# A change to a kernel

A Trainium2 kernel in raw Bass. Each change is traced through the code before it is run; then its result is given, and at the end why.

## The inputs

From the reference program:

~~~python
kernel_name = 'mk_decoder_postln_d1_seqx_r4_fa65c1'
~~~

The reference program's inputs, by name, type and shape:

~~~text
x: float32 [4, 1024, 256]
ctx_1024: float32 [4, 64, 256]
L0_attn_w_in: float32 [768, 256]
L0_attn_b_in: float32 [768]
L0_attn_conv_w: float32 [768, 3]
L0_attn_conv_b: float32 [768]
L0_attn_w1: float32 [64, 33]
L0_attn_b1: float32 [64]
L0_attn_w2: float32 [512, 64]
L0_attn_b2: float32 [512]
L0_attn_filt_bias: float32 [2, 256]
L0_attn_filt_decay: float32 [2, 256]
L0_attn_w_out: float32 [256, 256]
L0_attn_b_out: float32 [256]
L0_xattn_W_q: float32 [256, 256]
L0_xattn_b_q: float32 [256]
L0_xattn_W_k: float32 [256, 256]
L0_xattn_b_k: float32 [256]
L0_xattn_W_v: float32 [256, 256]
L0_xattn_b_v: float32 [256]
L0_xattn_W_out: float32 [256, 256]
L0_xattn_b_out: float32 [256]
L0_ffn_w_gate: float32 [1024, 256]
L0_ffn_w_up: float32 [1024, 256]
L0_ffn_w_down: float32 [256, 1024]
~~~

## The kernel

This version passes the check below. Parts that the changes do not touch are left out, as marked.

~~~python
from contextlib import ExitStack
import numpy as np
import concourse.bass as bass
from concourse import mybir
from concourse.alu_op_type import AluOpType as ALU
ACT = mybir.ActivationFunctionType
AX = mybir.AxisListType
F32 = mybir.dt.float32
F32R = mybir.dt.float32r
BF16 = mybir.dt.bfloat16
NB = 4
L = 1024
D = 256
KB = 1024
BASE = 16512
MAGIC = 1.5 * 2 ** 23
BEFORE = ((128, 0, 896), (32, 896, 96), (1, 992, 31))
AFTER = ((0, 128, 896), (896, 32, 96), (992, 1, 31))
class Count:
    def __init__(self, sem, step):
        self.sem, self.step, self.n = sem, step, 0
class Lane:
    def __init__(self, clocks, lag):
        self.items, self.met, self.clock, self.clocks, self.lag, self.table = [], {}, 0.0, clocks, lag, None
    def wait(self, points):
        for c, n in points:
            self.clock = max(self.clock, self.clocks[c, n])
            if self.met.get(c, 0) < n:
                self.met[c] = n
                self.items.append((None, c, n))
    def do(self, span, count, call, *args, **kw):
        self.items.append(((call, args, kw), count, 0))
        self.clock += span
        if count:
            count.n += count.step
            self.clocks[count, count.n] = self.clock + self.lag
            return count, count.n
    def emit(self, engine):
        for what, c, n in self.items:
            if what is None:
                engine.wait_ge(c.sem, n)
            else:
                call, args, kw = what
                ins = call(*args, **kw)
                if c is not None:
                    ins.then_inc(c.sem, c.step)
class Slots:
    def __init__(self, places):
        self.places, self.done = list(places), [()] * len(places)
    def next(self, clocks):
        free = [k for k, d in enumerate(self.done) if d is not None]
        return min(free, key=lambda k: max((clocks[p] for p in self.done[k]), default=0), default=None)
    def take(self, k):
        self.done[k] = None
        return k, self.places[k]
    def free(self, k, *points):
        self.done[k] = points
    def add(self, place, *points):
        self.places.append(place)
        self.done.append(points)
# ... lines 61 to 84 left out
        _, i, at, k = best
# ... lines 86 to 94 left out
def in_order(a):
    return np.ascontiguousarray(np.swapaxes(a.reshape(*a.shape[:-1], 32, 4, 8), -1, -3).reshape(a.shape))
def tables():
# ... lines 98 to 135 left out
    sums = np.zeros((128, 4, 32))
    again = np.zeros((4, 32, 4, 4, 2, 16))
# ... lines 138 to 146 left out
    def f(x, *s):
        return np.ascontiguousarray(x.reshape(*s).astype(np.float32))
    return {"f1": f(f1, 128, 256), "f2": f(f2, 128, 4096), "f3": f(f3, 128, 128), "f4": f(f4, 128, 2048),
            "pe_t": f(pe_t, 34, L), "neg_t": f(neg_t, 128, 8), "ident": np.eye(128, dtype=np.float32),
            "sums": f(sums, 128, 128), "again": f(again, 128, 512), "own": f(np.concatenate([-own8, own2], 1), 128, 10), "sel": f(sel, 128, 1024)[96:112].copy()}
def mm(n):
    return max(n, 128) / 600
def mmr(n):
    return max(n, 256) / 2400
def dv(n):
    return 0.065 + 0.00104 * n
def dv2(n):
    return 0.065 + 0.00052 * n
def ac(n, aps=0):
    return 0.08 + 0.093 * aps + 0.00084 * n
def po(n):
    return 0.15 + 0.0021 * n
def po1(n):
    return 0.3 + 0.00084 * n
def decoder(nc, A, out):
    ctx = ExitStack()
    with ctx:
        def at(name, shape, kb, dt=F32):
            return nc.alloc_sbuf_tensor_at(name, shape, dt, offset=BASE + int(kb * KB))
        counts, named, clocks = {}, {}, {}
        def C(name, step=1):
            if name not in counts:
                counts[name] = Count(ctx.enter_context(nc.semaphore(name)), step)
            return counts[name]
        pe, act, dve, pool = (Lane(clocks, lag) for lag in (0.2, 0.17, 0.15, 0.07))
        sp = Lane(clocks, 2.2)
        TE, SC, VE, GP, SY = nc.tensor, nc.scalar, nc.vector, nc.gpsimd, nc.sync
        def dma(name, dst, src):
            dst, src = (a.bitcast(F32) if a.dtype == F32R else a for a in (dst, src))
            return sp.do(0.63, C(name, 16), SY.dma_start, dst, src)
        T = at("T", [128, 32, 128], 0)
        YR = at("YR", [128, 32, 128], 16)
        kbuf = at("kbuf", [128, 2, 4, 256], 32)
        Y = at("Y", [128, 2, 2, 1024], 40)
        V = at("V", [128, 256, 8], 56)
        X0 = at("X0", [128, 256, 8], 64)
        X1 = at("X1", [128, 2, 1024], 72)
        xT = at("xT", [128, 2, 1024], 80)
        ct = at("ct", [128, 2, 1024], 88)
        v2 = at("v2", [128, 2, 512], 96)
        xr = at("xr", [128, 2, 4, 256], 100)
        H = at("H", [128, 2, 2, 2048], 108)
        xa012 = at("xa012", [128, 3, 8, 256], 140)
        win = at("win", [128, 2, 768], 164)
        wout = at("wout", [128, 2, 256], 170)
        f1 = at("f1", [128, 4, 64], 172)
        f2 = at("f2", [128, 32, 128], 173)
        f3 = at("f3", [128, 128], 189)
        f4 = at("f4", [128, 2, 32, 32], 189.5)
        ident = at("ident", [128, 128], 197.5)
        bout = at("bout", [128, 256], 198)
        small = at("small", [128, 128], 199)
        convp = small[:, 0:30].rearrange("p (m k) -> p m k", k=5)
# ... lines 205 to 211 left out
        sinT = at("sinT", [65, 1024], 44)
        w2a = at("w2a", [65, 512], 48)
        efd = at("efd", [128, 512], 50)
        fb = at("fb", [128, 512], 52)
        dec = at("dec", [128, 2, 512], 32)
        hd = at("hd", [128, 2, 512], 36)
        Vh = at("Vh", [128, 2, 256, 8], 140)
        u = at("u", [64, 1024], 156)
        q = at("q", [64, 1024], 160)
        xa3 = at("xa3", [128, 8, 256], 16)
        identb = at("identb", [128, 128], 199.5, BF16)
        ones = at("ones", [128, 128], 206)
        small2 = at("small2", [128, 256], 206.5)
        bq, bk, own, wsum, ws, wrs = (small2[:, a:b] for a, b in ((0, 2), (2, 4), (4, 14), (14, 17), (17, 20), (20, 23)))
        sm = small2[:, 24:104].rearrange("p (r n) -> p r n", r=2)
        gate_w = at("gate_w", [128, 2, 1024], 108, BF16)
        up_w = at("up_w", [128, 2, 1024], 112, BF16)
        down_w = at("down_w", [128, 8, 256], 116, BF16)
        wt = at("wt", [128, 2048], 64)
# ... lines 231 to 236 left out
        bv = at("bv", [128, 256], 169)
        kT = at("kT", [128, 2, 256], 204)
        kown = at("kown", [128, 2, 4, 2, 64], 56)
        khi = at("khi", [128, 2, 4, 2, 64], 60, F32R)
        klo = at("klo", [128, 2, 4, 2, 64], 120, F32R)
        sel = at("sel", [128, 1024], 200)
        kst = at("kst", [128, 4, 8, 128], 173, F32R)
        kmax = at("kmax", [128, 4, 2, 8, 64], 124, F32R)
        vb = at("vb", [128, 4, 8, 32], 32)
        sums = at("sums", [128, 4, 32], 105)
        again = at("again", [128, 4, 128], 105.5)
        mT = at("mT", [16, 512], 36.5, F32R)
        nm = at("nm", [128, 4, 16], 38.5)
        fsm = at("fsm", [128, 2, 64], 38.75)
        xaT = at("xaT", [128, 2, 2, 512], 40)
        qhi = at("qhi", [128, 2, 2, 512], 48, F32R)
        qlo = at("qlo", [128, 2, 2, 512], 24, F32R)
        qst = at("qst", [128, 2, 4, 512], 0, F32R)
        pr = [at("pr0", [128, 4, 512], 56), at("pr1", [128, 4, 512], 84)]
        cT = at("cT", [128, 2, 2, 512], 96)
        rden = at("rden", [128, 2, 128], 104)
        gb = at("gb", [128, 2, 1024], 64)
        hb = at("hb", [128, 3, 1024], 72)
        xqm = at("xqm", [128, 4, 256], 92)
        xqb = at("xqb", [128, 4, 256], 189.5, BF16)
        xqT = at("xqT", [128, 2, 2, 512], 191.5, BF16)
        hq = [at("hq0", [128, 1024], 195.5, BF16), at("hq1", [128, 1024], 120, BF16)]
        hT = at("hT", [128, 2, 8, 128], 200, BF16)
        ps = ctx.enter_context(nc.psum_tensor("ps", [128, 8, 512], F32))
        psC, psP, psS = Slots([0, 2]), Slots([4]), Slots([6, 7])
        kring, Yring, ctring, xring = Slots([0, 1]), Slots([0, 1]), Slots([0, 1]), Slots([0, 1])
        def xa(b, h):
            return xa012[:, b, 4 * h:4 * h + 4, :] if b < 3 else xa3[:, 4 * h:4 * h + 4, :]
        xT_d = A["xT"].rearrange("(k p) t -> p k t", p=128)
        x_d = A["x"].rearrange("b (n s k) d -> b s n k d", s=4, k=8)
        o_d = out.rearrange("b (n s k) d -> b s n k d", s=4, k=8)
        def halves(name):
            return A[name].rearrange("(k p) c -> p k c", p=128)
        def spread(name, n):
            return A[name].to_broadcast([128, n])
        def loads():
            yield sp, (), None
            dma("ld_win", convp, A["convp"].rearrange("p (m k) -> p m k", k=5))
            named["win"] = [dma("ld_win", win[:], halves("w_inT"))]
            named["xT 0"] = [dma("ld_xT", xT[:], xT_d[:, :, 0:L])]
            dma("ld_filt", w1a[:], A["w1a"])
            dma("ld_filt", peT[:], A["pe_t"])
            dma("ld_filt", efd[:], spread("fd", 512))
            dma("ld_filt", negt, A["neg_t"])
            dma("ld_filt", fb[:], spread("fb", 512))
            named["filt"] = [dma("ld_filt", w2a[:], A["w2a"])]
            dma("ld_f1", ident[:], A["ident"])
            named["f1"] = [dma("ld_f1", f1[:], A["f1"].rearrange("p (s m) -> p s m", s=4))]
            named["f2"] = [dma("ld_f2", f2[:], A["f2"].rearrange("p (j m) -> p j m", j=32))]
            dma("ld_f4", f3[:], A["f3"])
            dma("ld_f4", wout[:], halves("w_outT"))
            dma("ld_f4", bout[:], spread("b_out", 256))
            named["f4"] = [dma("ld_f4", f4[:], A["f4"].rearrange("p (g n m) -> p g n m", g=2, n=32))]
        def conv_constants():
# ... lines 296 to 303 left out
            dve.do(0.07, n, VE.scalar_tensor_tensor, edge[:, :, 1], w2, -1.0, b_in, ALU.mult, ALU.mult)
            t = dve.do(0.07, n, VE.tensor_tensor, cw3, w0, w1, ALU.add)
            dve.wait([t])
            t = dve.do(0.07, n, VE.tensor_tensor, cw3, cw3, w2, ALU.add)
            dve.wait([t])
            t = dve.do(0.07, n, VE.tensor_tensor, cw3, cw3, b_in, ALU.mult)
            dve.wait([t])
            named["conv constants"] = [dve.do(0.07, n, VE.tensor_tensor, cbias, cw3, c_b, ALU.add)]
        def step1(src, dst, *ready, dst_free=()):
            for c in range(4):
                k, b = yield pe, ("f1", *ready), psC
# ... lines 315 to 319 left out
                yield dve, (t, *dst_free), None
                o = dst[:, :, 32 * c:32 * c + 32].rearrange("p (s k) c -> p c s k", s=4)
                i = ps[:, b:b + 2, :].rearrange("p b (s c k) -> p c (b s) k", s=2, k=8)
                t1 = dve.do(dv(1024), C("dve_t1"), VE.transpose, o, i)
                psC.free(k, t1)
            return t1, t
        def step2(src, b, c):
            for jh in range(2):
                for ri in range(2):
                    for jp in range(2):
                        j = jp * 16 + 2 * c + jh
                        o = ps[64 * jp:64 * jp + 64, b, ri * 256 + jh * 128:ri * 256 + jh * 128 + 128]
                        t = pe.do(0.13, C("pe_s2") if (jh, ri, jp) == (1, 1, 1) else None, TE.matmul, o,
                                  f2[:, j, 64 * ri:64 * ri + 64], src[:, j, :], start=True, stop=True)
            return t
        def taps():
            k, b = yield pe, ("filt",), psS
            k2, b2 = yield pe, (), psS
# ... lines 338 to 362 left out
            for kk in range(8):
# ... lines 364 to 367 left out
                kh, hh = yield dve, (t, t_dec), hring
                t = dve.do(dv(512), n, VE.tensor_tensor, hd[:, hh, :], ps[:, b, :], dec[:, d, :], ALU.mult)
                psS.free(k, t)
                dring.free(kd, t)
                yield pool, (t,), None
                t = pool.do(po(512), C("pool_flt"), GP.tensor_tensor, Vh[:, :, :, kk], hd[:, hh, :].rearrange("p (o c) -> p o c", o=2),
                            fb[:].rearrange("p (o c) -> p o c", o=2), ALU.add)
                hring.free(kh, t)
            named["taps"] = [t]
        def filter_spectrum(o, dst):
            t1, _ = yield from step1(Vh[:, o], dst, "taps")
            for c in range(8):
                if c % 2 == 0:
# ... lines 381 to 383 left out
                b = b0 + c % 2
                t = step2(dst, b, c)
                yield act, (t,), None
                t_h = act.do(ac(512), C("act_h"), SC.copy, H[:, o, :, 256 * c:256 * c + 256], ps[:, b, :].rearrange("p (r n) -> p r n", r=2))
                if c % 2:
                    psC.free(k, t_h)
            named[f"filter {o}"] = [t_h]
        def order(turns, b, o):
            t1, t_v = yield from step1(V, T, *((f"v rows {b}", f"filter {o}") if o == 0 else (f"gate {b}",)))
            if o == 1:
                named[f"V read {b}"] = [t_v]
            free_yr = f"YR read {b} {o - 1}" if o else f"YR read {b - 1} 1"
            y_in = []
            for c in range(8):
                if c % 2 == 0:
# ... lines 399 to 401 left out
                bk = b0 + c % 2
                t = step2(T, bk, c)
                kk, ks = yield dve, (t, f"filter {o}"), kring
                i = ps[:, bk, :].rearrange("p (r n) -> p r n", r=2)
                for w in range(2):
                    h = H[:, o, w, 256 * c:256 * c + 256].unsqueeze(1).to_broadcast([128, 2, 256])
                    t_k = dve.do(dv(512), C("dve_prod") if w else None, VE.tensor_tensor, kbuf[:, ks, 2 * w:2 * w + 2, :], i, h, ALU.mult)
                if c % 2:
                    psC.free(k, t_k)
                n = 256 * (c % 4)
                if c % 4 == 0:
                    ky, ys = yield pool, (t_k,), Yring
                else:
                    yield pool, (t_k,), None
                pool.do(po(256), None, GP.tensor_tensor, Y[:, ys, 0, n:n + 256], kbuf[:, ks, 0, :], kbuf[:, ks, 3, :], ALU.subtract)
                t_y = pool.do(po(256), C("pool_y"), GP.tensor_tensor, Y[:, ys, 1, n:n + 256], kbuf[:, ks, 2, :], kbuf[:, ks, 1, :], ALU.add)
                kring.free(kk, t_y)
                if c % 2 == 1:
                    n = 512 * (c % 4 // 2)
                    yield sp, (t_y, free_yr), None
                    for jp in range(2):
                        for ri in range(2):
                            j = 16 * jp + 2 * c - 2
                            t_d = dma(f"ld_y{c // 2}", YR[64 * ri:64 * ri + 64, j:j + 4, :],
                                      Y[64 * jp:64 * jp + 64, ys, ri, n:n + 512].rearrange("p (j c) -> p j c", j=4))
                    y_in.append(t_d)
                    if c % 4 == 3:
                        Yring.free(ky, *y_in[-2:])
            named[f"S2 read {b} {o}"], named[f"product {b} {o}"] = [t], [t_k, t_y]
            for c in range(4):
                k, bk = yield pe, ("f4", *y_in), psC
                for e in range(2):
                    n = 32 * c + 16 * e
                    t = pe.do(mm(512), C("pe_s3") if e else None, TE.matmul, ps[:, bk + e, :], f3[:], YR[:, :, n:n + 16], start=True, stop=True)
                yield dve, (t,), None
                for e in range(2):
                    n = 32 * c + 16 * e
                    t3 = dve.do(dv(512), C("dve_t3"), VE.transpose, T[:, :, n:n + 16].rearrange("p n c -> p c n"),
                                ps[:, bk + e, :].rearrange("p (j c) -> p c j", j=32))
                psC.free(k, t3)
            named[f"YR read {b} {o}"] = [t]
            for h in range(2):
                if o:
                    kc, c = yield act, (), ctring
                    y = ct[:, c, :].rearrange("p (g k c) -> p g k c", g=2, k=4)
                    y_out = []
                k, b0 = yield pe, (t3,), psC
                for g in range(2):
# ... lines 450 to 457 left out
                    if o == 0:
                        yield dve, (t, f"x0 rows {b}"), None
                        cs, ks = slice(128 * g, 128 * g + 128), slice(4 * h, 4 * h + 4)
                        t_g = dve.do(dv(512), C("dve_g1"), VE.tensor_tensor, V[:, cs, ks], ps[:, bk, :].rearrange("p (k c) -> p c k", k=4),
                                     X0[:, cs, ks], ALU.mult)
                    else:
# ... lines 464 to 467 left out
                if o:
                    streams.append((turns["tail"], tail(b, h, kc, y, y_out)))
            if o == 0:
                named[f"gate {b}"] = [t_g]
            else:
                named[f"T read {b}"] = [t]
                if b == NB - 1:
                    for place in (0, 1):
                        psS.add(place, t_g)
                    psP.add(2, t_g)
        tails = {}
        named["YR read -1 1"] = []
        def chain(turns):
            yield from taps()
            yield from filter_spectrum(0, T)
            yield from filter_spectrum(1, YR)
            for b in range(NB):
                for o in range(2):
                    yield from order(turns, b, o)
        def projections(turns):
            for b in range(NB):
                for m in range(6):
                    k, p = yield pe, (f"xT {b}", "win"), psP
                    for h in range(2):
                        for i in range(2):
                            if h + i:
                                yield pe, (), None
                            t = pe.do(mm(512), C("pe_in") if h * i else None, TE.matmul, ps[:, p + h, :], win[:, i, 128 * m:128 * m + 128],
                                      xT[:, i, 512 * h:512 * h + 512], start=i == 0, stop=i == 1)
                    streams.append((turns["conv"], convolved(b, m, k, p, t)))
                if b + 1 < NB:
                    yield sp, (t,), None
                    named[f"xT {b + 1}"] = [dma("ld_xT", xT[:], xT_d[:, :, (b + 1) * L:(b + 2) * L])]
            named["xT read"] = [t]
        def convolved(b, m, k, p, t):
            src = ps[:, p:p + 2, :].rearrange("p b n -> p (b n)")
            if m < 4:
                kc, c = yield act, (t, "conv constants"), ctring
                dst = ct[:, c, :]
            else:
                yield act, (t, "conv constants", *((f"X1 read {b - 1}",) if b else ())), None
                dst = X1[:, m - 4, :]
            t = act.do(ac(1024, 2), C("act_cv"), SC.activation, dst[:, 0:1024], src, ACT.Identity, bias=cbias[:, m:m + 1], scale=convp[:, m, 1:2])
            yield dve, (t,), None
            t = dve.do(0.07, C("dve_cv"), VE.tensor_tensor, dst[:, 0:1024:1023], dst[:, 0:1024:1023], edge[:, m, :], ALU.add)
            for tap, spans in ((0, BEFORE), (2, AFTER)):
                t_a = t
                for d0, s0, n in spans:
                    yield dve, (t_a,), None
                    t = dve.do(dv(n) + 0.06, C("dve_cv"), VE.scalar_tensor_tensor, dst[:, d0:d0 + n], src[:, s0:s0 + n], convp[:, m, tap:tap + 1],
                               dst[:, d0:d0 + n], ALU.mult, ALU.add)
            psP.free(k, t)
            if m == 5:
                named[f"x1 {b}"] = [t]
            if m >= 4:
                return
            name, rows, free = (("v", V, f"V read {b - 1}"), ("x0", X0, f"gate {b - 1}"))[m // 2]
            g = m % 2
            for h in range(2):
                k, bk = yield pe, (t, "f1"), psS
                for kk in range(4):
                    n = 512 * h + 128 * kk
                    t_p = pe.do(0.11, C("pe_tr") if kk == 3 else None, TE.transpose, ps[:, bk, 128 * kk:128 * kk + 128], dst[:, n:n + 128], ident[:])
                yield act, (t_p, *((free,) if b else ())), None
                t_r = act.do(ac(512), C("act_row"), SC.copy, rows[:, 128 * g:128 * g + 128, 4 * h:4 * h + 4],
                             ps[:, bk, :].rearrange("p (k c) -> p c k", k=4))
                psS.free(k, t_r)
            ctring.free(kc, t_p)
            named.setdefault(f"{name} row {b}", []).append(t_r)
            if len(named[f"{name} row {b}"]) == 2:
                named[f"{name} rows {b}"] = named[f"{name} row {b}"]
        def residuals():
            for b in range(NB):
                for h in range(2):
                    k, x = yield sp, (), xring
                    for s in range(4):
                        t = dma(f"ld_xr{x}", xr[32 * s:32 * s + 32, x, :, :], x_d[b, s, :, 4 * h:4 * h + 4, :])
                    for i in range(4):
                        yield pool, (t, "f4"), None
                        t_x = pool.do(po(256), C("pool_xr"), GP.tensor_tensor, xr[:, x, i], xr[:, x, i], bout[:], ALU.add)
                    t = t_x
                    res[b, h] = k, x
                    named[f"xr {b} {h}"] = [t]
        res = {}
        lnring = Slots([0, 1])
        def layer_norm(x, ready):
            k, r = yield dve, ready, lnring
            st = sm[:, r, 0:24].rearrange("p (t k) -> p t k", k=6)
            mv = sm[:, r, 24:32].rearrange("p (t k) -> p t k", k=2)
            rs, nr = sm[:, r, 32:36], sm[:, r, 36:40]
            for i in range(4):
                if i:
                    yield dve, (), None
                t = dve.do(dv(256), C("dve_ln"), VE.bn_stats, st[:, i, :], x[:, i, :])
            yield dve, (t,), None
            for i in range(4):
                t = dve.do(0.075, C("dve_ln") if i == 3 else None, VE.bn_aggr, mv[:, i, :], st[:, i, :])
            n = C("pool_ln")
            yield pool, (t,), None
            t = pool.do(0.16, n, GP.tensor_scalar, rs, mv[:, :, 1], 1e-5, None, ALU.add)
            yield pool, (t,), None
            t = pool.do(0.96, n, GP.tensor_tensor, rs, rs, mhalf, ALU.pow)
            yield pool, (t,), None
            t = pool.do(0.16, n, GP.tensor_tensor, nr, mv[:, :, 0], rs, ALU.mult)
            yield pool, (t,), None
            t = pool.do(0.16, n, GP.tensor_scalar, nr, nr, -1.0, None, ALU.mult)
            yield act, (t,), None
            for i in range(4):
                if i:
                    yield act, (), None
                t = act.do(ac(256, 2), C("act_ln"), SC.activation, x[:, i, :], x[:, i, :], ACT.Identity, bias=nr[:, i:i + 1], scale=rs[:, i:i + 1])
            lnring.free(k, t)
            return t
        v2ring = Slots([0])
        def tail(b, h, kc, y, y_out):
            kv, _ = yield dve, (), v2ring
            for g in range(2):
# ... lines 585 to 587 left out
                yield dve, (t, f"x1 {b}"), None
                t_v = dve.do(dv(512), C("dve_g2"), VE.tensor_tensor, v2[:, g, :], ps[:, bk, :], X1[:, g, 512 * h:512 * h + 512], ALU.mult)
                psS.free(k, t_v)
            ctring.free(kc, t)
            tails.setdefault(b, []).append(t_v)
            if len(tails[b]) == 2:
                named[f"X1 read {b}"] = tails[b]
            dst = xa(b, h)
            for i in range(2):
                k, bk = yield pe, (t_v, "f4"), psS
                for e in range(2):
                    if e:
                        yield pe, (), None
                    for g in range(2):
                        n = 128 * (2 * i + e)
                        t = pe.do(mm(256), C("pe_wo") if (e, g) == (1, 1) else None, TE.matmul, ps[:, bk, 256 * e:256 * e + 256],
                                  v2[:, g, n:n + 128], wout[:, g, :], start=g == 0, stop=g == 1)
                yield dve, (t, f"xr {b} {h}", *(("YR read 3 1",) if b == 3 else ("filter 1",))), None
                kx, x = res[b, h]
                t_s = dve.do(dv(512), C("dve_sum"), VE.tensor_tensor, dst[:, 2 * i:2 * i + 2, :],
                             ps[:, bk, :].rearrange("p (e n) -> p e n", e=2), xr[:, x, 2 * i:2 * i + 2, :], ALU.add)
                psS.free(k, t_s)
            v2ring.free(kv, t)
            xring.free(kx, t_s)
            if b == NB - 1:
                ends.extend((t, t_s))
                if h:
                    named["tail read"] = ends
            t = yield from layer_norm(dst, (t_s,))
            named[f"xa {b} {h}"] = [t]
        ends = []
        def keys_values():
            yield sp, ("xT read",), None
            dma("ld_kv", ctxT[:], A["ctxT"].rearrange("(k p) (b n) -> p k b n", p=128, b=4))
            dma("ld_kv", wk[:], halves("W_kT"))
            dma("ld_kv", wv[:], halves("W_vT"))
            dma("ld_kv", bv[:], spread("b_v", 256))
            dma("ld_kv", sel[96:112, :], A["sel"])
            dma("ld_kv", small2[:, 0:14], A["small2"])
            dma("ld_kv", wq[:], halves("W_qT"))
            dma("ld_kv", wo[:], halves("W_oT"))
            t_l = dma("ld_kv", bo[:], spread("b_o", 256))
            yield dve, (), None
            dve.do(0.1, None, VE.tensor_copy, identb[:], ident[:])
            yield dve, ("product 3 1",), None
            t_z = dve.do(0.6, C("dve_z"), VE.memset, vb[:], 0.0)
            yield sp, ("tail read",), None
            dma("ld_sums", sums[:], A["sums"].rearrange("p (k n) -> p k n", k=4))
            named["sums"] = [dma("ld_sums", again[:], A["again"].rearrange("p (k n) -> p k n", k=4))]
            n = C("dve_kv")
            for m in range(2):
                k, b = yield pe, (t_l,), psS
                for i in range(2):
                    t = pe.do(mm(256), C("pe_kv") if i else None, TE.matmul, ps[:, b, 0:256].rearrange("p (b n) -> p b n", b=4),
                              wk[:, i, 128 * m:128 * m + 128], ctxT[:, i, :, 0:64], start=i == 0, stop=i == 1)
                yield dve, (t,), None
                t_k = dve.do(dv(256), n, VE.tensor_scalar, kT[:, m, :], ps[:, b, 0:256], bk[:, m:m + 1], 0.25, ALU.add, ALU.mult)
                psS.free(k, t_k)
            for b in range(NB):
                k, bk_ = yield pe, (t_l,), psS
                for i in range(2):
                    t = pe.do(mm(256), C("pe_kv") if i else None, TE.matmul, ps[:, bk_, 0:256], ctxT[:, i, b, :], wv[:, i, :],
                              start=i == 0, stop=i == 1)
                for h in range(2):
                    r = slice(64 * h, 64 * h + 64)
                    yield dve, (t, t_z), None
                    t_v = dve.do(dv(128), n, VE.tensor_tensor, vb[r, b, :, 16 * h:16 * h + 16],
                                 ps[r, bk_, 0:256].rearrange("p (a c) -> p a c", a=8)[:, :, 16 * h:16 * h + 16],
                                 bv[r, :].rearrange("p (a c) -> p a c", a=8)[:, :, 16 * h:16 * h + 16], ALU.add)
                psS.free(k, t_v)
            named["kv read"] = [t]
            named["values"] = [t_v]
            kb = kT[:].rearrange("p m (b n) -> p m b n", b=4)
            yield dve, (t_k, "V read 3"), None
            for m in range(2):
                t = dve.do(dv(512), n, VE.tensor_tensor, kown[:, m], kb[:, m].unsqueeze(2).to_broadcast([128, 4, 2, 64]),
                           own[:, 8:10].unsqueeze(1).unsqueeze(3).to_broadcast([128, 4, 2, 64]), ALU.mult)
            yield dve, (t,), None
            t = dve.do(dv2(1024), n, VE.tensor_copy, khi[:], kown[:])
            yield dve, (t, "product 3 0"), None
            t = dve.do(dv(1024), n, VE.tensor_tensor, klo[:], kown[:], khi[:].bitcast(F32), ALU.subtract)
            yield sp, (t, "S2 read 3 1"), None
            for p in range(8):
                m, r = p // 4, slice(32 * (p % 4), 32 * (p % 4) + 32)
                for z, src in enumerate((khi, khi, klo)):
                    t_c = dma("ld_kst", kst[32 * z:32 * z + 32, :, p, :], src[r, m].rearrange("p b h n -> p b (h n)"))
            yield dve, ("S2 read 3 1", t_l), None
            t_s = dve.do(dv(4096), n, VE.tensor_copy, kst[96:112, :, :, :],
                         sel[96:112, :].rearrange("p (a n) -> p a n", a=8).unsqueeze(1).to_broadcast([16, 4, 8, 128]))
            for b in range(NB):
                yield dve, ("product 3 1",), None
                for m in range(2):
                    t = dve.do(dv(512), n, VE.tensor_tensor, kmax[:, b, m], kb[:, m, b].unsqueeze(1).to_broadcast([128, 8, 64]),
                               own[:, 0:8].unsqueeze(2).to_broadcast([128, 8, 64]), ALU.mult)
            named["keys"] = [t_c, t_s, t]
            named["keys stacked"] = [t_c]
        def ternary():
            yield pool, (), None
            t_1 = pool.do(0.2, C("pool_w"), GP.memset, ones[:], 1.0)
            free = ("gate 3",)
            for i, (name, dst) in enumerate((("w_gateT", gate_w), ("w_upT", up_w), ("w_downT", down_w))):
                yield sp, free, None
                t = dma("ld_w", wt[:].rearrange("p (k n) -> p k n", k=dst.shape[1]), A[name].rearrange("(k p) n -> p k n", p=128))
                yield dve, (t,), None
                t = dve.do(dv(2048), C("dve_w"), VE.tensor_reduce, wsum[:, i:i + 1], wt[:], AX.X, ALU.add, apply_absolute_value=True)
                k, b = yield pe, (t, t_1), psS
                t = pe.do(0.22, C("pe_w"), TE.matmul, ps[:, b, 0:1], ones[:], wsum[:, i:i + 1], start=True, stop=True)
# ... lines 695 to 699 left out
                yield dve, (t,), None
                t = dve.do(dv2(2048), C("dve_w"), VE.tensor_scalar, wt[:], wt[:], wrs[:, i:i + 1], 1.0, ALU.mult, ALU.min)
                yield dve, (t,), None
                t = dve.do(dv2(2048), C("dve_w"), VE.tensor_scalar, wt[:], wt[:], -1.0, MAGIC, ALU.max, ALU.add)
                yield dve, (t, "product 3 0"), None
                t = dve.do(dv2(2048), C("dve_w"), VE.tensor_scalar, dst[:].rearrange("p k n -> p (k n)"), wt[:], -MAGIC, None, ALU.add)
                free = (t,)
            named["ternary"] = [t]
        psA, psG = psS, psP
        xTring, qring, string, prring, cTring, mring, rdring = (Slots(range(n)) for n in (2, 2, 1, 2, 2, 1, 2))
        def attention(head, b, h):
            x = xa(b, h)
            kx, sx = yield act, ("YR read 3 1",), xTring
            for i in range(2):
                k, bk = yield pe, (f"xa {b} {h}",), psA
                for t in range(4):
                    t_p = pe.do(0.11, C("pe_tr") if t == 3 else None, TE.transpose, ps[:, bk, 128 * t:128 * t + 128], x[:, t, 128 * i:128 * i + 128], ident[:])
                yield act, (t_p,), None
                t_x = act.do(ac(512), C("act_xT"), SC.copy, xaT[:, sx, i, :], ps[:, bk, :])
                psA.free(k, t_x)
            kq, sq = yield act, (), qring
            for m in range(2):
                k, bk = yield pe, (t_x, "keys"), psA
                for i in range(2):
                    t = pe.do(mm(512), C("pe_q") if i else None, TE.matmul, ps[:, bk, :], wq[:, i, 128 * m:128 * m + 128], xaT[:, sx, i, :],
                              start=i == 0, stop=i == 1)
                yield act, (t,), None
                t_h = act.do(ac(512, 1), C("act_q"), SC.activation, qhi[:, sq, m, :], ps[:, bk, :], ACT.Identity, bias=bq[:, m:m + 1])
                yield dve, (t_h,), None
                t_l = dve.do(dv(512), C("dve_q"), VE.scalar_tensor_tensor, qlo[:, sq, m, :], ps[:, bk, :], bq[:, m:m + 1],
                             qhi[:, sq, m, :].bitcast(F32), ALU.add, ALU.subtract)
                psA.free(k, t_l)
            xTring.free(kx, t)
            streams.append((head, maxima(b, h, sq, t_h)))
            yield sp, (t_l, "T read 3"), string
            for p in range(4):
                r = slice(32 * p, 32 * p + 32)
                for z, src in enumerate((qhi, qlo, qhi)):
                    t_d = dma("ld_st", qst[32 * z:32 * z + 32, :, p, :], src[r, sq, :, :])
                if p < 3:
                    yield sp, (), None
            for m in range(2):
                streams.append((head, heads(b, h, m)))
            yield sp, (f"max {b} {h}",), None
            t_d = dma("ld_st", qst[96:112].rearrange("p m n t -> p (m n) t"), mT[:].unsqueeze(1).to_broadcast([16, 8, 512]))
            named[f"stack {b} {h}"] = [t_d]
            mring.free(0, t_d)
            qring.free(kq, t_d)
            yield pool, (t_p, "keys"), None
            t_b = pool.do(po(1024), C("pool_bo"), GP.tensor_tensor, x, x, bo[:].unsqueeze(1).to_broadcast([128, 4, 256]), ALU.add)
            kt, st = yield act, ("tail read",), cTring
            places[b, h] = st
            named[f"cT place {b} {h}"] = []
            yield pe, (f"cT {b} {h} 0", f"cT {b} {h} 1"), None
            for i in range(2):
                k, bk = yield pe, (), psA
                for e in range(2):
                    for m in range(2):
                        n = 128 * (2 * i + e)
                        t = pe.do(mm(256), C("pe_o") if (e, m) == (1, 1) else None, TE.matmul, ps[:, bk, 256 * e:256 * e + 256],
                                  cT[:, st, m, n:n + 128], wo[:, m, :], start=m == 0, stop=m == 1)
                yield dve, (t, t_b), None
                t_s = dve.do(dv(512), C("dve_sum"), VE.tensor_tensor, x[:, 2 * i:2 * i + 2, :], ps[:, bk, :].rearrange("p (e n) -> p e n", e=2),
                             x[:, 2 * i:2 * i + 2, :], ALU.add)
                psA.free(k, t_s)
            cTring.free(kt, t)
            t = yield from layer_norm(x, (t_s,))
            named[f"xb {b} {h}"] = [t]
        places, scored = {}, {}
        def maxima(b, h, sq, t_h):
            yield dve, ("product 3 1",), mring
            for t in range(4):
                for m in range(2):
                    k, bk = yield pe, (t_h,), psA
                    t_p = pe.do(mmr(512), C("pe_max"), TE.matmul, ps[:, bk, :], qhi[:, sq, m, 128 * t:128 * t + 128],
                                kmax[:, b, m].rearrange("p h n -> p (h n)"), start=True, stop=True)
                    yield dve, (t_p,), None
                    t_n = dve.do(dv(512), C("dve_max"), VE.tensor_reduce, nm[:, t, 8 * m:8 * m + 8], ps[:, bk, :].rearrange("p (h n) -> p h n", n=64),
                                 AX.X, ALU.min)
                    psA.free(k, t_n)
            k, bk = yield pe, (t_n,), psA
            for t in range(4):
                t_p = pe.do(0.11, C("pe_tr") if t == 3 else None, TE.transpose, ps[0:16, bk, 128 * t:128 * t + 128], nm[:, t, :], ident[:])
            yield act, (t_p,), None
            t_m = act.do(ac(512), C("act_m"), SC.copy, mT[:], ps[0:16, bk, :])
            psA.free(k, t_m)
            named[f"max {b} {h}"] = [t_m]
# ... lines 787 to 824 left out
        def feed_forward(head, b, h):
# ... lines 826 to 866 left out
            stored.append(t)
        def tile(b, h, j, sf, sT, t_x, t_g):
            x = xa(b, h)
            sg, su, hm, h1, h2, sd = (fsm[:, sf, 4 * i + j:4 * i + j + 1] for i in range(2, 8))
# ... lines 871 to 915 left out
            t_s = dve.do(dv(256), C("dve_sum"), VE.scalar_tensor_tensor, x[:, j, :], ps[:, bk, 0:256], sd, x[:, j, :], ALU.mult, ALU.add)
# ... lines 917 to 927 left out
        go_on(streams, named, clocks)
        sp.wait(stored)
        block = ctx.enter_context(nc.Block())
        block.tensor(pe.emit)
# ... lines 932 to 962 left out
def kernel(**inputs):
    import concourse.bacc as _bacc
    from concourse.bass_utils import run_bass_kernel_spmd as _run
    nc = _bacc.Bacc("TRN2", target_bir_lowering=False, num_devices=1)
    arrays, args = {}, {}
    for name, a in layout(inputs).items():
        arrays[f"in_{name}_dram"] = a
        args[name] = nc.dram_tensor(f"in_{name}_dram", a.shape, mybir.dt.from_np(a.dtype), kind="ExternalInput").ap()
    out = nc.dram_tensor("out_0_dram", (NB, L, D), F32, kind="ExternalOutput").ap()
    decoder(nc, args, out)
    r = _run(nc, [arrays], core_ids=[0])
    return r.results[0]["out_0_dram"]
~~~

## The check

Each version is built for the chip and then run in the instruction-level simulator with its race detector on. The run must end, and the outputs must be finite and agree with the reference within bounds. A version can fail by a data race, a semaphore race, a deadlock, NaN or inf, wrong values, a read of memory that it has not written, or a refusal by the build. The simulator fills memory that was never written with NaN and refuses most reads of bytes that still belong to an earlier tile.

## Change 1, to the kernel above

~~~diff
--- before.py
+++ after.py
@@ -182,14 +182,14 @@
         T = at("T", [128, 32, 128], 0)
         YR = at("YR", [128, 32, 128], 16)
         kbuf = at("kbuf", [128, 2, 4, 256], 32)
-        Y = at("Y", [128, 2, 2, 1024], 40)
+        Y = at("Y", [128, 3, 2, 512], 40)
         V = at("V", [128, 256, 8], 56)
         X0 = at("X0", [128, 256, 8], 64)
         X1 = at("X1", [128, 2, 1024], 72)
-        xT = at("xT", [128, 2, 1024], 80)
+        xT = [[at("xT00", [128, 1024], 80), at("xT01", [128, 1024], 84)], [at("xT10", [128, 1024], 52), at("xT11", [128, 1024], 200)]]
         ct = at("ct", [128, 2, 1024], 88)
         v2 = at("v2", [128, 2, 512], 96)
-        xr = at("xr", [128, 2, 4, 256], 100)
+        xa3 = at("xa3", [128, 8, 256], 100)
         H = at("H", [128, 2, 2, 2048], 108)
         xa012 = at("xa012", [128, 3, 8, 256], 140)
         win = at("win", [128, 2, 768], 164)
@@ -218,7 +218,6 @@
         Vh = at("Vh", [128, 2, 256, 8], 140)
         u = at("u", [64, 1024], 156)
         q = at("q", [64, 1024], 160)
-        xa3 = at("xa3", [128, 8, 256], 16)
         identb = at("identb", [128, 128], 199.5, BF16)
         ones = at("ones", [128, 128], 206)
         small2 = at("small2", [128, 256], 206.5)
@@ -243,8 +242,8 @@
         kst = at("kst", [128, 4, 8, 128], 173, F32R)
         kmax = at("kmax", [128, 4, 2, 8, 64], 124, F32R)
         vb = at("vb", [128, 4, 8, 32], 32)
-        sums = at("sums", [128, 4, 32], 105)
-        again = at("again", [128, 4, 128], 105.5)
+        sums = at("sums", [128, 4, 32], 17)
+        again = at("again", [128, 4, 128], 17.5)
         mT = at("mT", [16, 512], 36.5, F32R)
         nm = at("nm", [128, 4, 16], 38.5)
         fsm = at("fsm", [128, 2, 64], 38.75)
@@ -253,18 +252,18 @@
         qlo = at("qlo", [128, 2, 2, 512], 24, F32R)
         qst = at("qst", [128, 2, 4, 512], 0, F32R)
         pr = [at("pr0", [128, 4, 512], 56), at("pr1", [128, 4, 512], 84)]
-        cT = at("cT", [128, 2, 2, 512], 96)
-        rden = at("rden", [128, 2, 128], 104)
+        cT = at("cT", [128, 2, 2, 512], 92)
+        rden = at("rden", [128, 2, 128], 16)
         gb = at("gb", [128, 2, 1024], 64)
         hb = at("hb", [128, 3, 1024], 72)
-        xqm = at("xqm", [128, 4, 256], 92)
+        xqm = at("xqm", [128, 4, 256], 20)
         xqb = at("xqb", [128, 4, 256], 189.5, BF16)
         xqT = at("xqT", [128, 2, 2, 512], 191.5, BF16)
         hq = [at("hq0", [128, 1024], 195.5, BF16), at("hq1", [128, 1024], 120, BF16)]
         hT = at("hT", [128, 2, 8, 128], 200, BF16)
         ps = ctx.enter_context(nc.psum_tensor("ps", [128, 8, 512], F32))
         psC, psP, psS = Slots([0, 2]), Slots([4]), Slots([6, 7])
-        kring, Yring, ctring, xring = Slots([0, 1]), Slots([0, 1]), Slots([0, 1]), Slots([0, 1])
+        kring, Yring, ctring, xTring = Slots([0, 1]), Slots([0, 1, 2]), Slots([0, 1]), Slots([1])
         def xa(b, h):
             return xa012[:, b, 4 * h:4 * h + 4, :] if b < 3 else xa3[:, 4 * h:4 * h + 4, :]
         xT_d = A["xT"].rearrange("(k p) t -> p k t", p=128)
@@ -278,7 +277,8 @@
             yield sp, (), None
             dma("ld_win", convp, A["convp"].rearrange("p (m k) -> p m k", k=5))
             named["win"] = [dma("ld_win", win[:], halves("w_inT"))]
-            named["xT 0"] = [dma("ld_xT", xT[:], xT_d[:, :, 0:L])]
+            for i in range(2):
+                named["xT 0"] = [dma("ld_xT0", xT[0][i][:], xT_d[:, i, 0:L])]
             dma("ld_filt", w1a[:], A["w1a"])
             dma("ld_filt", peT[:], A["pe_t"])
             dma("ld_filt", efd[:], spread("fd", 512))
@@ -408,8 +408,8 @@
                     t_k = dve.do(dv(512), C("dve_prod") if w else None, VE.tensor_tensor, kbuf[:, ks, 2 * w:2 * w + 2, :], i, h, ALU.mult)
                 if c % 2:
                     psC.free(k, t_k)
-                n = 256 * (c % 4)
-                if c % 4 == 0:
+                n = 256 * (c % 2)
+                if c % 2 == 0:
                     ky, ys = yield pool, (t_k,), Yring
                 else:
                     yield pool, (t_k,), None
@@ -417,16 +417,14 @@
                 t_y = pool.do(po(256), C("pool_y"), GP.tensor_tensor, Y[:, ys, 1, n:n + 256], kbuf[:, ks, 2, :], kbuf[:, ks, 1, :], ALU.add)
                 kring.free(kk, t_y)
                 if c % 2 == 1:
-                    n = 512 * (c % 4 // 2)
                     yield sp, (t_y, free_yr), None
                     for jp in range(2):
                         for ri in range(2):
                             j = 16 * jp + 2 * c - 2
                             t_d = dma(f"ld_y{c // 2}", YR[64 * ri:64 * ri + 64, j:j + 4, :],
-                                      Y[64 * jp:64 * jp + 64, ys, ri, n:n + 512].rearrange("p (j c) -> p j c", j=4))
+                                      Y[64 * jp:64 * jp + 64, ys, ri, :].rearrange("p (j c) -> p j c", j=4))
                     y_in.append(t_d)
-                    if c % 4 == 3:
-                        Yring.free(ky, *y_in[-2:])
+                    Yring.free(ky, t_d)
             named[f"S2 read {b} {o}"], named[f"product {b} {o}"] = [t], [t_k, t_y]
             for c in range(4):
                 k, bk = yield pe, ("f4", *y_in), psC
@@ -485,7 +483,12 @@
                 for o in range(2):
                     yield from order(turns, b, o)
         def projections(turns):
+            kx, x = 0, 0
             for b in range(NB):
+                if b + 1 < NB:
+                    kn, xn = yield sp, ("taps",), xTring
+                    for i in range(2):
+                        named[f"xT {b + 1}"] = [dma(f"ld_xT{xn}", xT[xn][i][:], xT_d[:, i, (b + 1) * L:(b + 2) * L])]
                 for m in range(6):
                     k, p = yield pe, (f"xT {b}", "win"), psP
                     for h in range(2):
@@ -493,12 +496,14 @@
                             if h + i:
                                 yield pe, (), None
                             t = pe.do(mm(512), C("pe_in") if h * i else None, TE.matmul, ps[:, p + h, :], win[:, i, 128 * m:128 * m + 128],
-                                      xT[:, i, 512 * h:512 * h + 512], start=i == 0, stop=i == 1)
+                                      xT[x][i][:, 512 * h:512 * h + 512], start=i == 0, stop=i == 1)
                     streams.append((turns["conv"], convolved(b, m, k, p, t)))
-                if b + 1 < NB:
-                    yield sp, (t,), None
-                    named[f"xT {b + 1}"] = [dma("ld_xT", xT[:], xT_d[:, :, (b + 1) * L:(b + 2) * L])]
-            named["xT read"] = [t]
+                if b == 0:
+                    xTring.add(0, t)
+                else:
+                    xTring.free(kx, t)
+                kx, x = kn, xn
+                named[f"xT read {b}"] = [t]
         def convolved(b, m, k, p, t):
             src = ps[:, p:p + 2, :].rearrange("p b n -> p (b n)")
             if m < 4:
@@ -539,16 +544,14 @@
         def residuals():
             for b in range(NB):
                 for h in range(2):
-                    k, x = yield sp, (), xring
+                    yield sp, ("filter 1",), None
+                    x = xa(b, h)
                     for s in range(4):
-                        t = dma(f"ld_xr{x}", xr[32 * s:32 * s + 32, x, :, :], x_d[b, s, :, 4 * h:4 * h + 4, :])
+                        t = dma(f"ld_xr{2 * b + h}", x[32 * s:32 * s + 32], x_d[b, s, :, 4 * h:4 * h + 4, :])
                     for i in range(4):
                         yield pool, (t, "f4"), None
-                        t_x = pool.do(po(256), C("pool_xr"), GP.tensor_tensor, xr[:, x, i], xr[:, x, i], bout[:], ALU.add)
-                    t = t_x
-                    res[b, h] = k, x
-                    named[f"xr {b} {h}"] = [t]
-        res = {}
+                        t_x = pool.do(po(256), C("pool_xr"), GP.tensor_tensor, x[:, i], x[:, i], bout[:], ALU.add)
+                    named[f"xr {b} {h}"] = [t_x]
         lnring = Slots([0, 1])
         def layer_norm(x, ready):
             k, r = yield dve, ready, lnring
@@ -602,13 +605,11 @@
                         n = 128 * (2 * i + e)
                         t = pe.do(mm(256), C("pe_wo") if (e, g) == (1, 1) else None, TE.matmul, ps[:, bk, 256 * e:256 * e + 256],
                                   v2[:, g, n:n + 128], wout[:, g, :], start=g == 0, stop=g == 1)
-                yield dve, (t, f"xr {b} {h}", *(("YR read 3 1",) if b == 3 else ("filter 1",))), None
-                kx, x = res[b, h]
-                t_s = dve.do(dv(512), C("dve_sum"), VE.tensor_tensor, dst[:, 2 * i:2 * i + 2, :],
-                             ps[:, bk, :].rearrange("p (e n) -> p e n", e=2), xr[:, x, 2 * i:2 * i + 2, :], ALU.add)
+                yield dve, (t, f"xr {b} {h}"), None
+                x = dst[:, 2 * i:2 * i + 2, :]
+                t_s = dve.do(dv(512), C("dve_sum"), VE.tensor_tensor, x, ps[:, bk, :].rearrange("p (e n) -> p e n", e=2), x, ALU.add)
                 psS.free(k, t_s)
             v2ring.free(kv, t)
-            xring.free(kx, t_s)
             if b == NB - 1:
                 ends.extend((t, t_s))
                 if h:
@@ -617,7 +618,7 @@
             named[f"xa {b} {h}"] = [t]
         ends = []
         def keys_values():
-            yield sp, ("xT read",), None
+            yield sp, ("xT read 2", "xT read 3"), None
             dma("ld_kv", ctxT[:], A["ctxT"].rearrange("(k p) (b n) -> p k b n", p=128, b=4))
             dma("ld_kv", wk[:], halves("W_kT"))
             dma("ld_kv", wv[:], halves("W_vT"))
@@ -631,7 +632,7 @@
             dve.do(0.1, None, VE.tensor_copy, identb[:], ident[:])
             yield dve, ("product 3 1",), None
             t_z = dve.do(0.6, C("dve_z"), VE.memset, vb[:], 0.0)
-            yield sp, ("tail read",), None
+            yield sp, ("YR read 3 1",), None
             dma("ld_sums", sums[:], A["sums"].rearrange("p (k n) -> p k n", k=4))
             named["sums"] = [dma("ld_sums", again[:], A["again"].rearrange("p (k n) -> p k n", k=4))]
             n = C("dve_kv")
@@ -706,10 +707,10 @@
                 free = (t,)
             named["ternary"] = [t]
         psA, psG = psS, psP
-        xTring, qring, string, prring, cTring, mring, rdring = (Slots(range(n)) for n in (2, 2, 1, 2, 2, 1, 2))
+        xaring, qring, string, prring, cTring, mring, rdring = (Slots(range(n)) for n in (2, 2, 1, 2, 2, 1, 2))
         def attention(head, b, h):
             x = xa(b, h)
-            kx, sx = yield act, ("YR read 3 1",), xTring
+            kx, sx = yield act, ("YR read 3 1", "xT read 3"), xaring
             for i in range(2):
                 k, bk = yield pe, (f"xa {b} {h}",), psA
                 for t in range(4):
@@ -729,7 +730,7 @@
                 t_l = dve.do(dv(512), C("dve_q"), VE.scalar_tensor_tensor, qlo[:, sq, m, :], ps[:, bk, :], bq[:, m:m + 1],
                              qhi[:, sq, m, :].bitcast(F32), ALU.add, ALU.subtract)
                 psA.free(k, t_l)
-            xTring.free(kx, t)
+            xaring.free(kx, t)
             streams.append((head, maxima(b, h, sq, t_h)))
             yield sp, (t_l, "T read 3"), string
             for p in range(4):
~~~

### Trace

1. The hunks in order.
 - Layout: `Y` becomes [128,3,2,512] at 40; `xT` becomes four 4 KiB tensors at 80, 84, 52 and 200. `xr` goes, and `xa3` moves from 16 to 100.
 - `sums` and `again` move from 105/105.5 to 17/17.5, `cT` from 96 to 92, `rden` from 104 to 16, `xqm` from 92 to 20.
 - Rings: `Yring` has three places, `xring` is gone, `xTring = Slots([1])`.
 - `loads`: batch 0 of x arrives as two DMAs on `ld_xT0`.
 - `order`: one Y slot per pair of c, freed by that pair's DMAs.
 - `projections`: next batch is prefetched after "taps"; names become "xT read b".
 - `residuals`: x is loaded straight into `xa(b, h)` after "filter 1", semaphores `ld_xr0..7`.
 - `tail`: the sum is in place, with fewer waits.
 - `keys_values`: waits on "xT read 2", "xT read 3", and on "YR read 3 1" before `sums`.
 - `attention`: a ring is renamed and "xT read 3" is added.

2. Byte map in KiB. Y is 3·2·512·4 = 12 KiB, 40–52. xT10 is 52–56, V starts at 56. xT00/xT01 are 80–88, ct 88–96, v2 96–100, xa3 100–108, H from 108. xT11 is 200–204, kT from 204. In the chain phase the printed buffers do not collide. Later, rden is 16–17, sums 17–17.5, again 17.5–19.5, xqm 20–24, qlo 24–32: disjoint. The offsets of `w1a`, `peT`, `negt`, `ctxT`, `wk`, `wv`, `wq`, `wo`, `bo` are in left-out lines.

3. The Y ring by hand. c=0: `if c % 2 == 0` takes slot 0, n=0. c=1: n=256, then four DMAs on `ld_y0` read `Y[..., ys, ri, :]`, 512 elements as 4×128, matching `YR[..., j:j + 4, :]`. `Yring.free(ky, t_d)` carries the count 64. Pairs 1 and 2 take slots 1 and 2. At c=6 the likely choice is slot 0, and pool waits `ld_y0` ≥ 64 before rewriting it.
 Is 64 enough? The Trainium skill says only the full count of a DMA's increments shows that its data landed. Four DMAs give 64, so all four are done.

4. Can a later `ld_y0` increment satisfy that wait? The next order's `ld_y0` DMAs wait on `free_yr`, which is the PE read following the wait on all of `y_in`. Thus the first 64 are complete before any of the next 64 is issued, whatever slot `next` picks. `y_in` still gets four points, one per semaphore.

5. x ring by hand. Batch 0 reads `xT[0]`. At b=0 the prefetch takes index 0, place 1, so batch 1 goes to `xT[1]` on `ld_xT1`. After m=5, `xTring.add(0, t)` makes index 1, place 0, and (kx, x) = (0, 1).
 b=1: index 0 is taken, so index 1 is chosen; batch 2 goes to `xT[0]` after batch 0's last matmul. Then `free(0, t)`, (kx, x) = (1, 0).
 b=2: index 0 gives place 1; batch 3 goes to `xT[1]` after batch 1's last matmul. b=3 reads x=1, with no prefetch. Each batch is read where it was written.
 The saved `t` is never None: the last trip has h=i=1, which carries `C("pe_in")`.
 Counts: `ld_xT0` is 32 for batch 0, 64 for batch 2; the second load is issued after PE passed 32. Both waits are full counts.

6. First write of xT10 over `fb` (52–54): is the last read of `fb` done? The load waits on "taps", the last pool add reading `fb`. Its producer chain runs through the PE, activation and vector work of the filter, so whatever filter inputs sit near 54–56 or at 200 are read by then as well. Does holding batch 0's projections behind "taps" cycle? `chain` runs `yield from taps()` first, and the printed part of it asks only for "filt" and PSUM slots, so it does not need projections.

7. Reuse after the projections. `sel` lands at 200–204 and kv loads may land in 80–88; both follow `("xT read 2", "xT read 3")`. Batch 2 is the last in 80–88, batch 3 in 52–56 and 200–204. `qhi` (48–56) overlaps xT10: attention's first act yield waits on "xT read 3", and act writes `qhi` later on the same lane. Y's 40–52 under `xaT` and `qhi` is closed by "YR read 3 1", a PE read after all Y DMAs.

8. Residuals into `xa`. xa012 140–164 overlaps Vh (140–156), u and q. `yield sp, ("filter 1",)` waits on the spectrum copy that follows the step1 transposes of `Vh[:, 1]`, and taps came earlier. xa3 at 100–108 lies over old xr, whose loads used to start unguarded. Shapes: `x[32 * s:32 * s + 32]` is [32,4,256], equal to the x_d slice. Each semaphore sees 64 once. Pool adds `bout` with all operands in SBUF, as the Trainium skill requires of GPSIMD.

9. Tail in place. DVE adds one PSUM operand and `x`, writing `x` at identical addresses: elementwise, at most one PSUM tensor input. The wait `xr b h` is the fourth pool add's count, so all four slices are written. That point implies "filter 1". The dropped "YR read 3 1" for b=3 protected xa3 at 16, which is no longer there. `res`, `kx` and `xring` have no printed user left.

10. `sums` at 17–19.5 overlies YR; its SP wait is now "YR read 3 1", the last PE read of YR. `rden` and `xqm` also overlie YR. Their writers are in left-out lines, but the heads come after the stacking that attention starts behind "YR read 3 1".

11. `cT` at 92–100 overlies ct's second slot and v2. `sums` no longer implies "tail read"; does anything else? Attention yields `act, ("tail read",), cTring` before setting `places[b, h]` and naming "cT place". A user of cT needs `places`, so by then every batch-3 tail instruction has been placed. The DVE `t_s` there waits on the PE `wout` matmul, which follows the ct reads on PE and the v2 reads themselves. A later DVE write of cT therefore comes after that wait in program order, and an act write after act's own wait. ct is covered by the same points, since v2 is made from its matmuls. How `heads` writes cT is left out, so only these orders can be set down.

12. Does running ahead in x block any ring? A convolved stream can hold psS while waiting on "gate b-1" or "V read b-1". Those names come from step1 and the gate, which use psC and wait on rows of the earlier batch. ctring is asked for by the chain only at o=1, after "V read" is named. No cycle shows.

13. Weighing. Shapes, ring indices and counts agree, and each moved buffer has a printed wait. The riskiest new access is cT over ct and v2 once `sums` stopped waiting for the tail; `yield act, ("tail read",), cTring` closes it as far as printed lines show. Next is xT10/xT11 over filter data, closed by "taps". The forecast is a pass, with the left-out heads and offsets as the remaining doubt.

Verdict before the run: it passes the check (chance of passing: 82 in 100).

### Result

The version passed the check.

## Why change 1 passed

A near version failed with a semaphore race:

~~~text
SemaphoreRace: Pool (I-7060) waits for semaphore $118 ld_xr0 >= 64, which can be met by SP (I-7827) (incremented it to 16), SP (I-7828) (incremented it to 32), SP (I-7829) (incremented it to 48), SP (I-7830) (incremented it to 64) and also by SP (I-7829) (incremented it to 48), SP (I-7830) (incremented it to 64), SP (I-7835) (incremented it to 80), SP (I-7836) (incremented it to 96): on hardware the wait may pass after either.
~~~

From that version to this one:

~~~diff
--- before.py
+++ after.py
@@ -548,5 +548,5 @@
                     x = xa(b, h)
                     for s in range(4):
-                        t = dma(f"ld_xr{h}", x[32 * s:32 * s + 32], x_d[b, s, :, 4 * h:4 * h + 4, :])
+                        t = dma(f"ld_xr{2 * b + h}", x[32 * s:32 * s + 32], x_d[b, s, :, 4 * h:4 * h + 4, :])
                     for i in range(4):
                         yield pool, (t, "f4"), None
~~~

The easiest place to break is `residuals`. The removed `k, x = yield sp, (), xring` made each reuse of `ld_xr{x}` wait until the earlier half had been consumed by the tail. Now `yield sp, ("filter 1",), None` is the only SP wait, and every half has its own `xa(b, h)`, so loads for later batches can be in flight beside earlier ones.

What keeps this right is `dma(f"ld_xr{2 * b + h}", ...)`: eight semaphores, each incremented by four DMAs to 64 and no further. The wait for 64 then has only one set of increments.

The near version used `ld_xr{h}`, so batches 0 and 1 shared `ld_xr0`. Its message shows Pool (I-7060) waiting for 64, which SP I-7827 to I-7830 can meet, but also I-7829, I-7830, I-7835 and I-7836. The last two are likely the next batch's loads. The rule comes from the message and agrees with the Trainium skill: a queue does not make an earlier DMA's writes land before a later DMA's, and two in flight on one semaphore can fill the count early, so each in-flight slot needs its own semaphore when a wait counts only that slot. Pool could then add `bout` to rows not yet loaded; on a chip, not run.

The trace in hindsight. The forecast was right. Step 8 decided it with "Each semaphore sees 64 once", which holds: four DMAs of 16 on each of eight names. It gave no reason why sharing would fail, and step 13 ranked `cT` as the riskiest access instead.

Step 6 is false in "asks only for "filt" and PSUM slots": `taps` also asks for `hring`. Step 9 is false in "`kx`" having "no printed user left": `projections` and `attention` use that name; only the tail's is gone. Step 11 is false in "every batch-3 tail instruction has been placed": `named["tail read"] = ends` precedes that tail's `layer_norm`. Step 2 is too broad in "In the chain phase the printed buffers do not collide": `chain` begins with `taps`, whose `fb` at 52 lies under xT10, as step 6 says. Step 10's "17–19.5" is `sums` and `again` together; `sums` alone ends at 17.5. Step 13 is false in "each moved buffer has a printed wait": the writers of `rden` and `xqm` are in left-out lines, as step 10 says.

Steps 2, 6, 10 and 11 rested partly on left-out lines. The pass settles those overlaps and step 12's deadlock doubt for the simulator only.

To carry over. When a change removes the ring wait that spaced out DMA loads, check that no two groups of loads that can be in flight together increment the same semaphore when a wait counts only one of them.
